# A change to a kernel

A Trainium2 kernel in raw Bass. Each change is traced through the code before it is run; then its result is given, and at the end why.

## The inputs

From the reference program:

~~~python
kernel_name = 'mk_early_fusion_embed_d1_tok_img256_r4_35f27a'
~~~

The reference program's inputs, by name, type and shape:

~~~text
x: float32 [8, 64, 64, 3]
x_txt: int32 [8, 512]
fside_BS_continuous_positions: float32 [8, 512]
L0_tok_fc0_w: float32 [3, 64]
L0_tok_fc0_b: float32 [64]
L0_tok_w1r: float32 [4, 64, 64, 16, 16]
L0_tok_w1i: float32 [4, 64, 64, 16, 16]
L0_tok_w2r: float32 [4, 64, 64, 16, 16]
L0_tok_w2i: float32 [4, 64, 64, 16, 16]
L0_tok_pw_w: float32 [4, 64, 64]
L0_tok_pw_b: float32 [4, 64]
L0_tok_gamma: float32 [4, 64]
L0_tok_beta: float32 [4, 64]
L0_tok_fc1_w: float32 [64, 128]
L0_tok_fc1_b: float32 [128]
L0_tok_fc2_w: float32 [128, 1]
L0_tok_fc2_b: float32 [1]
L0_txt_emb: float32 [64, 64]
L0_txt_locality_shapes: float32 [64, 4]
L0_txt_w1: float32 [128, 64, 7]
L0_txt_b1: float32 [128]
L0_txt_w2: float32 [64, 128, 5]
L0_txt_b2: float32 [64]
L0_txt_w3: float32 [1, 64, 3]
L0_txt_b3: float32 [1]
L0_txt_multiscale_widths: float32 [4]
L0_txt_scale_weights: float32 [4]
L0_attn_A_diag: float32 [64]
L0_attn_G_diag: float32 [64]
L0_attn_dt: float32 [64]
L0_attn_Bmat: float32 [64, 64, 2]
L0_attn_Cmat: float32 [64, 64, 2]
L0_attn_D: float32 [64]
L0_ffn_router_w1: float32 [64, 32]
L0_ffn_router_b1: float32 [32]
L0_ffn_router_w2: float32 [32, 6]
L0_ffn_router_b2: float32 [6]
L0_ffn_expert_w1: float32 [6, 64, 64]
L0_ffn_expert_b1: float32 [6, 64]
L0_ffn_expert_w2: float32 [6, 64, 64]
L0_ffn_expert_b2: float32 [6, 64]
L0_ffn_expert_w3: float32 [6, 64, 64]
L0_ffn_expert_b3: float32 [6, 64]
~~~

## The kernel

This version passes the check below. Parts that the changes do not touch are left out, as marked.

~~~python
from contextlib import ExitStack
import concourse.bass as bass
from concourse import mybir
import numpy as np
F32 = mybir.dt.float32
I32 = mybir.dt.int32
ALU = mybir.AluOpType
ACT = mybir.ActivationFunctionType
AX_X = mybir.AxisListType.X
P = 128
B, BP = 8, 4
X = Y = 64
C = D = 64
LAYERS = 4
KX, KY = 32, 16
PX = X * Y
NPAIR = X // 2
S = 512
ST = S // P
SCALES = 4
L = X + S
TILES = B * L // P
TT = B * ST
T = 32
CH = L // T
E, EP = 6, 3
# ... lines 27 to 44 stand in the diff
            return ctx.enter_context(nc.sbuf_tensor(name, shape, dt))
        def sem(name):
            return ctx.enter_context(nc.semaphore(name))
# ... lines 48 to 57 stand in the diff
        banks = [ctx.enter_context(nc.psum_tensor(f"bank{i}", [P, 512], F32)) for i in range(8)]
        zdram = nc.dram_tensor("zdram", (4, 8, 4, 16, 64), F32).ap()
# ... lines 60 to 77 stand in the diff
        a_in = [sem(f"a_in{i}") for i in range(4)]
# ... lines 79 to 85 stand in the diff
        img_in = sem("img_in")
        ln_dve = sem("ln_dve"); ln_act = sem("ln_act"); tp_mm = sem("tp_mm"); tp_out = sem("tp_out")
        pw_mm = sem("pw_mm"); pw_out = sem("pw_out"); bu_mm = sem("bu_mm"); bu_out = sem("bu_out")
        st_mm = sem("st_mm"); st_out = sem("st_out"); cy_mm = sem("cy_mm"); cy_out = sem("cy_out")
        fx_mm = sem("fx_mm"); fx_out = sem("fx_out"); ao_mm = sem("ao_mm"); ao_out = sem("ao_out")
        tp2_mm = sem("tp2_mm"); tp2_out = sem("tp2_out")
        rh_mm = sem("rh_mm"); rh_act = sem("rh_act"); lg_mm = sem("lg_mm"); gate = sem("gate")
        gate_act = sem("gate_act"); gt_mm = sem("gt_mm"); gt_out = sem("gt_out")
# ... lines 94 to 117 stand in the diff
        sx4 = sx.rearrange("p (g c j) -> p g c j", c=CH, j=T)
        mp = hb1[:, 2 * B * L:2 * B * L + (T + 1) * P].rearrange("p (k n) -> p k n", n=P)
        cy = hb1[:, 14336:14336 + 16 * CH].rearrange("p (g c) -> p g c", c=CH)
# ... lines 121 to 128 left out
        wr1 = wring[:, :, :].rearrange("p a n -> p (a n)")
        lg = wr1[:, 0:216].rearrange("p (t e) -> p t e", e=E)
        pr = wr1[:, 216:432].rearrange("p (t e) -> p t e", e=E)
# ... lines 132 to 142 stand in the diff
            src = banks[4 + ky % 2][:, :].rearrange("p (b k) -> p b k", b=BP)
            for part in range(2):
# ... lines 145 to 150 left out
                eng.wait_ge(s_act, 8 * l + n // 2)
# ... lines 152 to 176 stand in the diff
                def z_read(ky):
                    sp.wait_ge(z_out[ky % 4], 64 * (4 * l + ky // 4 + 1))
                    sp.dma_start(z2[ky % 4], zdram[ky % 4].rearrange("k q (r b) o -> (k q r) (b o)", r=2)
                                 ).then_inc(z_in[ky % 4], 16)
                for ky in range(KY):
                    filled = sp.snap(16 * l + ky + 1)
                    if ky >= 4:
                        used = sp.snap(16 * l + ky - 3)
                        sp.wait_ge(i1_mm, used)
                    sp.wait_ge(zs_ready, filled)
                    for q in range(4):
                        sp.dma_start(zdram[ky % 4, :, q].rearrange("k m o -> m k o"),
                                     zs[ky % 2][32 * q:32 * q + 16, :].rearrange("m (k o) -> m k o", k=8)
# ... lines 190 to 196 stand in the diff
                             stage[0:8, 512 * (4 + b % 2):512 * (5 + b % 2)]).then_inc(img_in, 16)
                sp.wait_ge(img_in, 16 * (b + 1))
            sp.wait_ge(res, 9)
            for b in range(B):
                sp.dma_start(out[b, X:L, :].rearrange("(t p) d -> p t d", p=P),
                             w1t[:, ST * b:ST * (b + 1), :]).then_inc(stored, 16)
                sp.dma_start(out[b, 0:X, :], w1t[64 * (b % 2):64 * (b % 2) + 64, TT + b // 2, :]).then_inc(stored, 16)
            sp.wait_ge(stored, 32 * B)
        @block.gpsimd
        def _(pool):
            for i in range(2):
# ... lines 208 to 225 stand in the diff
            def link(ins):
                links[0] += 1
# ... lines 228 to 237 stand in the diff
                if b >= 2:
# ... lines 239 to 241 left out
                V.tensor_scalar(oh[i][0:64, 3:3 + S], t[0:64, :], c("vocab", slice(0, 64)), None, ALU.is_equal)
                V.tensor_scalar(oh[i][64:128, 2:2 + S], t[64:128, :], c("vocab", slice(64, 128)), None,
                                ALU.is_equal).then_inc(onehot, 1)
# ... lines 245 to 249 left out
            V.tensor_copy(embt[:, ST * (B - 1):ST * B, :],
                          banks[6][:, 0:ST * 68].rearrange("p (t e) -> p t e", e=68)).then_inc(emb_out, 1)
            dve.wait_ge(emb_out, B)
            lp = [embt[:, :, 64 + k] for k in range(4)]
            cen, ph, absw, amp, cxs = tv[:, 0], tv[:, 1], tv[:, 2], tv[:, 3], tv[:, 4]
            rw = [tv[:, 5 + s] for s in range(SCALES)]
            sw2 = tv[:, 10, 0:SCALES]
            link(V.tensor_scalar(tv[:, 9], lp[0], 0.05, None, ALU.mult))
# ... lines 258 to 329 stand in the diff
                dve.wait_ge(bn_mm, l + 1)
                m, v, om, ov = bn[:, 0:1], bn[:, 1:2], banks[0][:, 0:1], banks[0][:, 1:2]
                V.tensor_tensor(bn[:, 2:4], bn[:, 0:2], banks[0][:, 0:2], ALU.add)
                V.tensor_tensor(bn[:, 4:5], m, om, ALU.subtract).then_inc(bn_dve, 1)
# ... lines 334 to 338 left out
                V.tensor_tensor(bn[:, 8:9], bn[:, 5:6], bn[:, 6:7], ALU.add).then_inc(bn_dve, 1)
# ... lines 340 to 342 left out
                V.tensor_tensor(bn[:, 11:12], bn[:, 10:11], lcst[:, 129:130], ALU.mult).then_inc(bn_rs, 1)
                dve.wait_ge(bn_rs, 2 * l + 1)
# ... lines 345 to 350 stand in the diff
                    dve.wait_ge(img_in, 16 * (b - 1))
                V.tensor_scalar(stage[0:8, 512 * (4 + b % 2):512 * (5 + b % 2)], banks[4 + b % 2][0:8, :],
                                c("fc2_b", slice(0, 8)), None, ALU.add).then_inc(ft_ready, 1)
            def layer_norm(src, dst, tmp, k):
# ... lines 355 to 359 left out
                V.tensor_scalar(lnv[:, 3], lnv[:, 2], 1.0 / D, EPS, ALU.mult, ALU.add).then_inc(ln_dve, 1)
                dve.wait_ge(ln_act, k)
                link(V.reciprocal(lnv[:, 5], lnv[:, 4]))
# ... lines 363 to 368 stand in the diff
            link(V.tensor_tensor(o(1), dts, agd[:, 0:1], ALU.mult))
            link(V.tensor_tensor(o(2), agd[:, 1:2], o(1), ALU.subtract))
# ... lines 371 to 382 left out
            lo, hi = slice(0, 64), slice(64, 128)
# ... lines 384 to 387 left out
            V.tensor_scalar(mp[:, 1, 0:64], c("eye2"), o(10), None, ALU.mult)
            V.tensor_scalar(mp[:, 1, 64:128], c("eye2"), o(11), None, ALU.mult)
            V.tensor_scalar(mrow[:, 0:64], c("eye2"), o(12), None, ALU.mult)
            V.tensor_scalar(mrow[:, 64:128], c("eye2"), o(13), None, ALU.mult).then_inc(pw_out, 1)
# ... lines 392 to 397 left out
            link(V.tensor_tensor(w1, un, c("dvec").unsqueeze(1).to_broadcast([P, TILES, D]), ALU.mult))
# ... lines 399 to 439 left out
            for rank in range(2):
                top = (p1, p2)[rank]
                eq, sel, nxt = gv[:, 3 * rank], gv[:, 3 * rank + 1], gv[:, 3 * rank + 2]
# ... lines 443 to 463 left out
            for n in range(9):
                for k in range(EP):
# ... lines 466 to 471 left out
                    V.tensor_tensor(hb3[n % 2][:, 512 * k:512 * (k + 1)], banks[4 + m % 2][:, :],
                                    hb2[n % 2][:, 512 * k:512 * (k + 1)], ALU.mult).then_inc(gb_out, 1)
                dve.wait_ge(e3_mm, n + 1)
                V.tensor_tensor(w1t[:, 4 * n:4 * n + 4, :], banks[6 + n % 2][:, 0:256].rearrange("p (t d) -> p t d", d=D),
                                h2[:, 4 * n:4 * n + 4, :], ALU.add).then_inc(res, 1)
# ... lines 477 to 483 stand in the diff
                act.wait_ge(conv1_mm, b + 1)
                if b >= 2:
                    act.wait_ge(conv2_mm, b - 1)
                A(g1[i][:, 2:2 + S], banks[i][:, :], ACT.Gelu, bias=c("cb1")).then_inc(conv1_act, 1)
# ... lines 488 to 490 left out
                A(g2[i][:, 1:1 + S], banks[2 + i][0:64, :], ACT.Gelu, bias=c("cb2", slice(0, 64))).then_inc(conv2_act, 1)
# ... lines 492 to 508 stand in the diff
                A(hbuf[:, bp, 512 * xg:512 * (xg + 1)], banks[4 + n % 4][:, :], ACT.Identity,
                  bias=c("fc0_b")).then_inc(fc0_act, 1)
# ... lines 511 to 522 stand in the diff
                        ins = A(dst, src, ACT.Copy)
# ... lines 524 to 557 stand in the diff
            for m in range(18):
                act.wait_ge(bu_mm, m + 1)
                A(sx[:, 512 * m:512 * (m + 1)], banks[4 + m % 2][:, :], ACT.Copy, scale=co[:, 0:1]).then_inc(bu_out, 1)
            act.wait_ge(ln_dve, 3)
            A(lnv[:, 4], lnv[:, 3], ACT.Sqrt).then_inc(ln_act, 1)
# ... lines 563 to 573 left out
            for n in range(9):
# ... lines 575 to 581 left out
                for k in range(EP):
# ... lines 583 to 586 left out
                    A(hb2[n % 2][:, 512 * k:512 * (k + 1)], banks[2 + m % 2][:, :], ACT.Relu,
                      bias=c("eb2", lo=k, n=1)).then_inc(e2_act, 1)
# ... lines 589 to 595 stand in the diff
                if b >= 2:
# ... lines 597 to 615 left out
                for st in range(ST):
                    for t in range(3):
# ... lines 618 to 643 stand in the diff
                        pe.wait_ge(h_ready, 16 * l + xp // 2 + 1)
                    if xp >= 2:
                        pe.wait_ge(xt_ready, 32 * l + xp - 1)
# ... lines 647 to 650 left out
                for xp in range(NPAIR):
                    if xp < NPAIR - 1:
                        to_rows(xp + 1)
                    g, half = xp // 2, xp % 2
                    pe.wait_ge(xt_ready, 32 * l + xp + 1)
                    if half == 0 and g >= 2:
# ... lines 657 to 662 stand in the diff
                    if ky >= 2:
                        spectrum_done(pe, l, ky - 1)
                    for bp in range(BP):
# ... lines 666 to 668 left out
                def inverse_x(ky):
# ... lines 670 to 707 stand in the diff
                pe.wait_ge(fc1_act, n + 1)
                if xg == 0 and b >= 2:
# ... lines 710 to 713 left out
            for n in range(64):
                b, xg = n // 8, n % 8
# ... lines 716 to 830 left out
def spectra():
    th = 2 * np.pi / X
    x = np.arange(X)
    ky = np.arange(KY)
    kx = np.concatenate([np.arange(16), np.arange(48, 64)])
    dft_y = np.zeros((2, Y, 2, 2, KY))
# ... lines 837 to 846 left out
    dft_x = fwd.reshape(16, 4, 2, -1).transpose(1, 2, 0, 3).reshape(P, 128)
# ... lines 848 to 851 left out
    idft_y = np.zeros((4, 2, KY, 4, Y))
# ... lines 853 to 857 left out
def kernel(**inputs):
# ... lines 859 to 861 left out
    tk = {k[7:]: v for k, v in a.items() if k.startswith("L0_tok_")}
    tx = {k[7:]: v for k, v in a.items() if k.startswith("L0_txt_")}
# ... lines 864 to 878 stand in the diff
        put("fc0", tk["fc0_w"], 3 * b2, r)
        put("fc0_b", tk["fc0_b"][:, None], r)
# ... lines 881 to 911 left out
    lc = np.zeros((LAYERS, P, 131), f4)
    for b2 in range(2):
        r = slice(64 * b2, 64 * b2 + 64)
        lc[:, r, r] = tk["pw_w"].transpose(0, 2, 1)
# ... lines 916 to 925 stand in the diff
    out = nc.dram_tensor("out", (B, L, D), F32, kind="ExternalOutput").ap()
    build_program(nc, *args, out)
    r = run_bass_kernel_spmd(nc, [arrays], core_ids=[0])
    return r.results[0]["out"]
~~~

## The check

Each version is built for the chip and then run in the instruction-level simulator with its race detector on. The run must end, and the outputs must be finite and agree with the reference within bounds. A version can fail by a data race, a semaphore race, a deadlock, NaN or inf, wrong values, a read of memory that it has not written, or a refusal by the build. The simulator fills memory that was never written with NaN and refuses most reads of bytes that still belong to an earlier tile.

## Change 1, to the kernel above

~~~diff
--- before.py
+++ after.py
@@ -27,18 +27,36 @@
 EPS = 1e-5
 TWO_PI_IN = 2 * np.pi * (1 - 2.0 ** -21)
 NW = 4
-COLS = [("ident", 128), ("dft_y", 64), ("dft_x", 128), ("idft_x", 128), ("idft_y", 256), ("swap", 128),
-        ("fc0", 128), ("fc0_b", 1), ("fc1", 128), ("fc1_b", 1), ("fc2", 15), ("fc2_b", 1),
-        ("cw1", 512), ("cb1", 1), ("cw2", 320), ("cb2", 1), ("cw3", 3), ("cb3", 1), ("emb", 68),
-        ("vocab", 1), ("bytepos", ST), ("widths", SCALES), ("swts", SCALES), ("agd", 3), ("eye2", 64),
-        ("bmat", 256), ("cmat", 128), ("dvec", 64), ("rw1", 32), ("rb1", 1), ("rw2", 6),
-        ("ew1", 384), ("eb1", 3), ("ew2", 384), ("eb2", 3), ("ew3", 192), ("eb3", 64), ("sel", 384)]
-AT, _n = {}, 0
-for _name, _w in COLS:
-    AT[_name] = (_n, _n + _w)
-    _n += _w
-CW = _n
-def build_program(nc, xs, toks, pos, consts, lconst, wspec, out):
+WC = KX * C // 2
+TILES_OF_CONSTANTS = {
+    "main": [("ident", 128), ("dft_y", 64), ("dft_x", 128), ("idft_x", 128), ("idft_y", 256), ("swap", 128),
+             ("fc0", 128), ("fc0_b", 1), ("fc1", 128), ("fc1_b", 1), ("fc2", 15), ("fc2_b", 1)],
+    "text": [("cw1", 512), ("cb1", 1), ("cw2", 320), ("cb2", 1), ("cw3", 3), ("cb3", 1), ("emb", 68),
+             ("vocab", 1), ("bytepos", ST), ("widths", SCALES), ("swts", SCALES)],
+    "tail": [("agd", 3), ("eye2", 64), ("bmat", 256), ("cmat", 128), ("dvec", 64), ("rw1", 32), ("rb1", 1),
+             ("rw2", 6), ("ew1", 384), ("eb1", 3), ("ew2", 384), ("eb2", 3), ("ew3", 192), ("eb3", 64),
+             ("sel", 384)],
+}
+AT, WIDTH = {}, {}
+for _tile, _cols in TILES_OF_CONSTANTS.items():
+    _n = 0
+    for _name, _w in _cols:
+        AT[_name] = (_tile, _n, _n + _w)
+        _n += _w
+    WIDTH[_tile] = _n
+UNITS = 16
+AT_STEP = {}
+for _u in range(4):
+    for _k, _part in enumerate("zurp"):
+        AT_STEP["forward", 8 * _u + 2 * _k + 1] = (_u, _part)
+for _u in range(5):
+    for _k, _part in enumerate(("z", "ur", "p")):
+        AT_STEP["mix", 3 * _u + _k] = (4 + _u, _part)
+for _u in range(7):
+    for _k, _part in enumerate("zurp"):
+        AT_STEP["out", 4 * _u + _k] = (9 + _u, _part)
+AT_STEP["out", 30] = (UNITS, "p")
+def build_program(nc, xs, toks, pos, cmain, ctext, ctail, lconst, wspec, out):
     nc.disable_value_cache = True
     with ExitStack() as ctx:
         def sb(name, shape, dt=F32):
@@ -48,10 +66,20 @@
         hbuf = sb("hbuf", [P, BP, PX])
         abuf = sb("abuf", [P, 16, B * C])
         spec = sb("spec", [P, KY, 2 * KX, B])
-        wring = sb("wring", [P, NW, KX * C])
-        stage = sb("stage", [P, 10 * 512])
+        wring = sb("wring", [P, NW, WC])
+        stage = sb("stage", [P, 6 * 512])
         tok = sb("tok", [P, TILES, D])
-        cst = sb("cst", [P, CW])
+        amps = sb("amps", [P, TT, D])
+        tv = sb("tv", [P, 12, TT])
+        posb = sb("posb", [P, S])
+        xd = sb("xd", [P, S])
+        eb = sb("eb", [P, 2, 1024])
+        rb = sb("rb", [P, 2, 1024])
+        kb = sb("kb", [P, S])
+        basis = sb("basis", [P, S])
+        ampr = sb("ampr", [P, 2, D])
+        fieldt = sb("fieldt", [D, S])
+        cst = sb("cst", [P, WIDTH["main"]])
         lcst = sb("lcst", [P, 131])
         stats = sb("stats", [P, 32, 6])
         bn = sb("bn", [P, 16])
@@ -60,18 +88,27 @@
         xt = [stage[:, 512 * i:512 * (i + 1)] for i in range(2)]
         af = [stage[:, 512 * (2 + i):512 * (3 + i)] for i in range(4)]
         zs = [stage[:, 512 * i:512 * (i + 1)] for i in range(2)]
-        z2 = [stage[0:64, 512 * (2 + i):512 * (3 + i)] for i in range(4)]
-        ys = [stage[:, 512 * (6 + i):512 * (7 + i)] for i in range(4)]
+        NO = 3
+        z2 = [stage[64 * (i % 2):64 * (i % 2) + 64, 512 * (2 + i // 2):512 * (3 + i // 2)] for i in range(4)]
+        NY = 2
+        ys = [stage[:, 512 * (4 + i):512 * (5 + i)] for i in range(NY)]
+        ab1 = abuf[:, :, :].rearrange("p a n -> p (a n)")
+        hb1 = hbuf[:, :, :].rearrange("p a n -> p (a n)")
+        sp1 = spec[:, :, :, :].rearrange("p a b c -> p (a b c)")
+        csts = {"main": cst, "text": ab1[:, 4608:4608 + WIDTH["text"]], "tail": ab1[:, 5632:5632 + WIDTH["tail"]]}
         def c(name, rows=slice(0, P), lo=0, n=None):
-            a, b = AT[name]
-            return cst[rows, a + lo:(b if n is None else a + lo + n)]
+            tile, a, b = AT[name]
+            return csts[tile][rows, a + lo:(b if n is None else a + lo + n)]
         const_in = sem("const_in")
         toks_in = sem("toks_in"); onehot = sem("onehot"); pad0 = sem("pad0")
         conv1_mm = sem("conv1_mm"); conv1_act = sem("conv1_act"); conv2_mm = sem("conv2_mm")
         conv2_act = sem("conv2_act"); ctx_mm = sem("ctx_mm"); emb_mm = sem("emb_mm"); emb_out = sem("emb_out")
         tvec = sem("tvec"); tact = sem("tact")
-        pos_in = sem("pos_in"); zk = sem("zk"); zsq = sem("zsq"); expd = sem("expd"); sind = sem("sind")
-        basis = sem("basis"); field_mm = sem("field_mm"); field_out = sem("field_out"); vch = sem("vch")
+        tail_in = sem("tail_in"); text_in = sem("text_in")
+        pos_in = sem("pos_in"); z_done = sem("z_done"); r_done = sem("r_done"); squared = sem("squared")
+        exp_done = sem("exp_done"); sin_done = sem("sin_done"); product = sem("product"); e_free = sem("e_free")
+        summed = sem("summed"); field_mm = sem("field_mm"); field_sb = sem("field_sb"); field_tr = sem("field_tr")
+        field_out = sem("field_out"); vch = sem("vch"); dstep = sem("dstep"); pstep = sem("pstep")
         x_in = sem("x_in"); fc0_mm = sem("fc0_mm"); h_ready = sem("h_ready"); lc_in = sem("lc_in")
         w_in = [sem(f"w_in{i}") for i in range(NW)]
         t_mm = sem("t_mm"); xt_ready = sem("xt_ready"); f1_mm = sem("f1_mm"); af_ready = sem("af_ready")
@@ -79,7 +116,7 @@
         f2_mm = sem("f2_mm"); s_act = sem("s_act"); s_dve = sem("s_dve"); mix_mm = sem("mix_mm")
         zs_ready = sem("zs_ready"); z_out = [sem(f"z_out{i}") for i in range(4)]
         z_in = [sem(f"z_in{i}") for i in range(4)]
-        i1_mm = sem("i1_mm"); ys_ready = sem("ys_ready"); y_in = [sem(f"y_in{i}") for i in range(4)]
+        i1_mm = sem("i1_mm"); ys_ready = sem("ys_ready"); y_in = [sem(f"y_in{i}") for i in range(NY)]
         o_mm = sem("o_mm"); o_stats = sem("o_stats"); o_act = sem("o_act"); bn_dve = sem("bn_dve")
         bn_mm = sem("bn_mm"); bn_act = sem("bn_act")
         fc1_mm = sem("fc1_mm"); fc1_act = sem("fc1_act"); fc2_mm = sem("fc2_mm"); fc0_act = sem("fc0_act"); bn_rs = sem("bn_rs"); ft_ready = sem("ft_ready")
@@ -94,24 +131,12 @@
         e1_mm = sem("e1_mm"); e1_act = sem("e1_act"); e2_mm = sem("e2_mm"); e2_act = sem("e2_act")
         gb_mm = sem("gb_mm"); gb_out = sem("gb_out"); e3_mm = sem("e3_mm"); res = sem("res")
         stored = sem("stored")
-        ab1 = abuf[:, :, :].rearrange("p a n -> p (a n)")
         toki = ab1[:, 0:1024].bitcast(I32)
         oh = [ab1[:, 1024 + 520 * i:1024 + 520 * (i + 1)] for i in range(2)]
         g1 = [ab1[:, 2064 + 516 * i:2064 + 516 * (i + 1)] for i in range(2)]
         g2 = [ab1[0:64, 3096 + 516 * i:3096 + 516 * (i + 1)] for i in range(2)]
-        sp1 = spec[:, :, :, :].rearrange("p a b c -> p (a b c)")
-        embt = sp1[:, 0:TT * 68].rearrange("p (t e) -> p t e", e=68)
-        amps = sp1[:, TT * 68:TT * 132].rearrange("p (t e) -> p t e", e=64)
-        tv = sp1[:, TT * 132:TT * 132 + 24 * TT].rearrange("p (k t) -> p k t", t=TT)
-        hb1 = hbuf[:, :, :].rearrange("p a n -> p (a n)")
-        posb = hb1[:, 0:1024]
-        xd = [hb1[:, 1024 + 512 * i:1536 + 512 * i] for i in range(2)]
-        zz = [hb1[:, 2048 + 2048 * i:4096 + 2048 * i] for i in range(2)]
-        kk = [hb1[:, 10240 + 2048 * i:12288 + 2048 * i].bitcast(I32) for i in range(2)]
-        rr = [hb1[:, 6144 + 2048 * i:8192 + 2048 * i] for i in range(2)]
-        ex = [hb1[:, 10240 + 2048 * i:12288 + 2048 * i] for i in range(2)]
-        bas = [hb1[:, 14336 + 512 * i:14848 + 512 * i] for i in range(2)]
-        xin = wring[0:6, 0:2, :].rearrange("p a n -> p (a n)")
+        embt = hb1[:, 0:TT * 68].rearrange("p (t e) -> p t e", e=68)
+        xin = [sp1[0:6, PX * i:PX * (i + 1)] for i in range(2)]
         ut = ab1[0:64, 0:B * L]
         utb = ut.rearrange("p (b t) -> p b t", b=B)
         sx = hb1[:, 0:2 * B * L]
@@ -132,11 +157,11 @@
         gv = wr1[:, 432:432 + 216 * 6].rearrange("p (k t e) -> p k t e", k=6, e=E)
         gs = wr1[:, 1728:1728 + 12 * TILES].rearrange("p (k t) -> p k t", t=TILES)
         gates = wr1[:, 2200:2416].rearrange("p (t e) -> p t e", e=E)
-        rh = [wr1[0:33, 2560 + 512 * i:3072 + 512 * i] for i in range(2)]
+        rh = [stage[0:33, 512 * i:512 * (i + 1)] for i in range(2)]
         hb0 = [hb1[:, 1536 * i:1536 * (i + 1)] for i in range(2)]
         hb2 = [hb1[:, 3072 + 1536 * i:3072 + 1536 * (i + 1)] for i in range(2)]
         hb3 = [hb1[:, 6144 + 1536 * i:6144 + 1536 * (i + 1)] for i in range(2)]
-        w1t = wr1[:, 4096:4096 + 2304].rearrange("p (t d) -> p t d", d=D)
+        w1t = tok
         def bc(v, n):
             return v.unsqueeze(2).to_broadcast([P, v.shape[1], n])
         def spectrum_parts(ky):
@@ -152,25 +177,36 @@
         block = ctx.enter_context(nc.Block())
         @block.sync
         def _(sp):
-            sp.dma_start(cst[:, :], consts).then_inc(const_in, 16)
+            sp.dma_start(csts["text"], ctext).then_inc(text_in, 16)
             for b in range(B):
                 if b >= 2:
                     sp.wait_ge(onehot, b - 1)
-                sp.dma_start(toki[:, 512 * (b % 2):512 * (b % 2 + 1)],
-                             toks[b:b + 1, :].to_broadcast([P, S])).then_inc(toks_in, 16)
-                if b < 7:
-                    sp.wait_ge(toks_in, 16 * (b + 1))
-            for b in range(B):
-                if b >= 2:
-                    sp.wait_ge(zk, ST * (b - 1))
-                sp.dma_start(posb[:, 512 * (b % 2):512 * (b % 2 + 1)], pos[b:b + 1, :].to_broadcast([P, S])
-                             ).then_inc(pos_in, 16)
-                sp.wait_ge(pos_in, 16 * (b + 1))
+                sp.dma_start(toki[:, 512 * (b % 2):512 * (b % 2 + 1)], toks[b:b + 1, :].to_broadcast([P, S])
+                             ).then_inc(toks_in, 16)
+                sp.wait_ge(toks_in, 16 * (b + 1))
+                if b == 0:
+                    sp.dma_start(cst[:, :], cmain).then_inc(const_in, 16)
             for bp in range(BP):
-                if bp:
-                    sp.wait_ge(fc0_mm, 8 * bp)
-                sp.dma_start(xin, xs[bp]).then_inc(x_in, 16)
+                if bp >= 2:
+                    sp.wait_ge(fc0_mm, 8 * (bp - 1))
+                sp.dma_start(xin[bp % 2], xs[bp]).then_inc(x_in, 16)
+                sp.wait_ge(x_in, 16 * (bp + 1))
             with sp.Fori(0, LAYERS) as l:
+                def weights(n):
+                    used = sp.snap(32 * l + n + 1)
+                    sp.wait_ge(mix_mm, used)
+                    sp.wait_ge(const_in, 16)
+                    sp.dma_start(wring[:, n % NW, :], wspec[bass.ds(2 * KY * l + n, 1)].rearrange("l p n -> (l p) n")
+                                 ).then_inc(w_in[n % NW], 16)
+                def positions(i):
+                    sp.dma_start(posb[:, :], pos[bass.ds(2 * l + i, 1), :].to_broadcast([P, S])).then_inc(pos_in, 16)
+                started = sp.snap(16 * l + 1)
+                halfway = sp.snap(16 * l + UNITS // 2 - 1)
+                sp.wait_ge(h_ready, started)
+                sp.wait_ge(const_in, 16)
+                positions(0)
+                for n in range(NW):
+                    weights(n)
                 for g in range(16):
                     sp.wait_ge(af_ready, 16 * l + g + 1)
                     sp.dma_start(abuf[g::16, :, :].rearrange("p a n -> p (a n)"), af[g % 4]).then_inc(a_in[g % 4], 16)
@@ -190,7 +226,15 @@
                                      ).then_inc(z_out[ky % 4], 16)
                     if ky:
                         z_read(ky - 1)
+                    for n in range(2 * ky + NW, min(2 * ky + NW + 2, 2 * KY)):
+                        weights(n)
+                    if ky == 7:
+                        sp.wait_ge(z_done, halfway)
+                        sp.wait_ge(const_in, 16)
+                        positions(1)
                 z_read(KY - 1)
+            sp.wait_ge(h_ready, 16 * (LAYERS + 1))
+            sp.dma_start(csts["tail"], ctail).then_inc(tail_in, 16)
             for b in range(B):
                 sp.wait_ge(ft_ready, b + 1)
                 sp.dma_start(tok[64 * (b % 2):64 * (b % 2) + 64, TT + b // 2, :],
@@ -208,18 +252,33 @@
                 nc.gpsimd.memset(oh[i], 0.0)
                 nc.gpsimd.memset(g1[i], 0.0)
                 nc.gpsimd.memset(g2[i], 0.0).then_inc(pad0, 1)
-            with pool.Fori(0, TT, 2) as i:
-                for j in range(2):
-                    pool.wait_ge(zk, i + j + 1)
-                    nc.gpsimd.tensor_tensor(zz[j], zz[j], zz[j], ALU.mult).then_inc(zsq, 1)
+            nc.gpsimd.memset(ampr[:, 0, :], 0.0).then_inc(e_free, 1)
+            nc.gpsimd.memset(ampr[:, 1, :], 0.0).then_inc(summed, 1)
+            nc.gpsimd.memset(basis[:, :], 0.0).then_inc(field_mm, 1)
+            pool.wait_ge(tvec, 1)
+            G = nc.gpsimd.tensor_tensor
             with pool.Fori(0, LAYERS) as l:
-                for ky in range(KY):
-                    if ky == NW:
+                def unit_sum(m):
+                    e, t = eb[:, m % 2, :], m // 2
+                    pool.wait_ge(product, 16 * l + m + 1)
+                    if m % 2 == 0:
+                        pool.wait_ge(field_mm, 8 * l + t + 1)
+                        G(basis[:, :], e[:, 0:S], e[:, S:2 * S], ALU.add).then_inc(e_free, 1)
+                        nc.gpsimd.tensor_copy(ampr[:, t % 2, :], amps[:, bass.ds(8 * l + t, 1), :].rearrange("p a d -> p (a d)")
+                                              ).then_inc(pstep, 1)
+                    else:
+                        G(e[:, 0:S], e[:, 0:S], e[:, S:2 * S], ALU.add).then_inc(pstep, 1)
+                        pool.wait_ge(pstep, 16 * l + 2 * t + 2)
+                        G(basis[:, :], basis[:, :], e[:, 0:S], ALU.add).then_inc(summed, 1)
+                for m in range(UNITS):
+                    pool.wait_ge(z_done, 16 * l + m + 1)
+                    G(eb[:, m % 2, :], eb[:, m % 2, :], eb[:, m % 2, :], ALU.mult).then_inc(squared, 1)
+                    if m == NW:
                         pool.wait_ge(h_ready, 16 * l + 16)
                         pool.dma_start(lcst[:, :], lconst[bass.ds(l, 1)].rearrange("l p n -> (l p) n")).then_inc(lc_in, 16)
-                    pool.wait_ge(mix_mm, 16 * l + ky + 1)
-                    pool.dma_start(wring[:, ky % NW, :], wspec[bass.ds(KY * l + ky, 1)].rearrange("l p n -> (l p) n")
-                                   ).then_inc(w_in[ky % NW], 16)
+                    if m:
+                        unit_sum(m - 1)
+                unit_sum(UNITS - 1)
         @block.vector
         def _(dve):
             links = [0]
@@ -228,10 +287,8 @@
                 ins.then_inc(vch, 1)
                 dve.wait_ge(vch, links[0])
             V = nc.vector
-            dve.wait_ge(const_in, 16)
+            dve.wait_ge(text_in, 16)
             dve.wait_ge(pad0, 2)
-            im = c("cmat", slice(64, 128), lo=64, n=64)
-            link(V.tensor_scalar(im, im, -1.0, None, ALU.mult))
             for b in range(B):
                 i = b % 2
                 dve.wait_ge(toks_in, 16 * (b + 1))
@@ -258,72 +315,81 @@
             link(V.tensor_tensor(cen.rearrange("p (b t) -> p b t", t=ST), tv[:, 9].rearrange("p (b t) -> p b t", t=ST),
                                  c("bytepos").unsqueeze(1).to_broadcast([P, B, ST]), ALU.add))
             link(V.tensor_scalar(ph, lp[3], 0.5, 0.25, ALU.mult, ALU.add))
-            link(V.tensor_scalar(tv[:, 11], lp[1], -1.0, None, ALU.mult))
-            link(V.tensor_tensor(absw, lp[1], tv[:, 11], ALU.max))
+            link(V.tensor_scalar(tv[:, 9], lp[1], -1.0, None, ALU.mult))
+            link(V.tensor_tensor(absw, lp[1], tv[:, 9], ALU.max))
             for s in range(SCALES):
                 link(V.tensor_scalar(rw[s], absw, c("widths", lo=s, n=1), EPS, ALU.mult, ALU.add))
                 link(V.reciprocal(rw[s], rw[s]))
             link(V.tensor_tensor(sw2, c("swts"), c("swts"), ALU.mult))
             dve.wait_ge(tact, 2)
-            link(V.tensor_tensor(amp, cxs, tv[:, 13], ALU.mult))
-            link(V.tensor_tensor(amps, embt[:, :, 0:D], bc(amp, D), ALU.mult))
-            V.tensor_copy(tv[:, 14], amp).then_inc(tvec, 1)
-            def product(i):
-                j = i % 2
-                dve.wait_ge(sind, i + 1)
-                for s in range(SCALES):
-                    q = slice(512 * s, 512 * (s + 1))
-                    ins = V.scalar_tensor_tensor(out=ex[j][:, q], in0=ex[j][:, q], scalar=sw2[:, s:s + 1],
-                                                 in1=rr[j][:, q], op0=ALU.mult, op1=ALU.mult)
-                link(ins)
-                link(V.tensor_tensor(ex[j][:, 0:1024], ex[j][:, 0:1024], ex[j][:, 1024:2048], ALU.add))
-                if i >= 2:
-                    dve.wait_ge(field_mm, i - 1)
-                V.tensor_tensor(bas[j], ex[j][:, 0:512], ex[j][:, 512:1024], ALU.add).then_inc(basis, 1)
-            def field(b):
-                dve.wait_ge(field_mm, ST * (b + 1))
-                for pt in range(ST):
-                    ins = V.tensor_copy(tok[:, ST * b + pt, :], banks[4 + pt][:, 0:D])
-                ins.then_inc(field_out, 1)
-            for i in range(TT):
-                b, st, j = i // ST, i % ST, i % 2
-                if st == 0:
-                    dve.wait_ge(pos_in, 16 * (b + 1))
-                link(V.tensor_scalar(xd[j], posb[:, 512 * (b % 2):512 * (b % 2 + 1)], cen[:, i:i + 1], None, ALU.subtract))
-                if i >= 2:
-                    dve.wait_ge(expd, i - 1)
-                for s in range(SCALES):
-                    ins = V.tensor_scalar(zz[j][:, 512 * s:512 * (s + 1)], xd[j], rw[s][:, i:i + 1], None, ALU.mult)
-                link(ins)
-                link(V.tensor_scalar(rr[j], zz[j], ph[:, i:i + 1], None, ALU.add))
-                link(V.tensor_copy(kk[j], rr[j]))
-                V.tensor_tensor(rr[j], rr[j], kk[j], ALU.subtract).then_inc(zk, 1)
-                dve.wait_ge(zk, i + 1)
-                if i >= 1:
-                    product(i - 1)
-                    if st == 0:
-                        field(b - 1)
-            product(TT - 1)
-            field(B - 1)
+            link(V.tensor_tensor(amp, cxs, tv[:, 11], ALU.mult))
+            link(V.tensor_tensor(amps[:, :, :], embt[:, :, 0:D], bc(amp, D), ALU.mult))
+            V.tensor_copy(tv[:, 9], amp).then_inc(tvec, 1)
+            CHAINED = 56
+            def basis_part(l, stage_name, step, chained):
+                m, part = AT_STEP.get((stage_name, step), (0, ""))
+                t, e, r = m // 2, eb[:, m % 2, :], rb[:, m % 2, :]
+                def chain(ins):
+                    chained[0] += 1
+                    ins.then_inc(dstep, 1)
+                    dve.wait_ge(dstep, CHAINED * l + chained[0])
+                def of_byte(v):
+                    return v[:, bass.ds(8 * l + t, 1)]
+                if "z" in part:
+                    if m % 2 == 0:
+                        dve.wait_ge(e_free, 8 * l + m // 2 + 1)
+                        if m % 8 == 0:
+                            dve.wait_ge(pos_in, 32 * l + 16 * (t // ST) + 16)
+                        chain(V.tensor_scalar(xd[:, :], posb[:, :], of_byte(cen), None, ALU.subtract))
+                    else:
+                        dve.wait_ge(summed, 8 * l + m // 2 + 1)
+                    for k in range(2):
+                        ins = V.tensor_scalar(e[:, S * k:S * (k + 1)], xd[:, :], of_byte(rw[2 * (m % 2) + k]), None, ALU.mult)
+                    ins.then_inc(z_done, 1)
+                if "u" in part:
+                    for k in range(2):
+                        ins = V.tensor_scalar(r[:, S * k:S * (k + 1)], xd[:, :], of_byte(rw[2 * (m % 2) + k]), of_byte(ph),
+                                              ALU.mult, ALU.add)
+                    chain(ins)
+                if "r" in part:
+                    for k in range(2):
+                        rk = r[:, S * k:S * (k + 1)]
+                        chain(V.tensor_copy(kb[:, :].bitcast(I32), rk))
+                        ins = V.tensor_tensor(rk, rk, kb[:, :].bitcast(I32), ALU.subtract)
+                    ins.then_inc(r_done, 1)
+                if "p" in part and m:
+                    e, r = eb[:, (m - 1) % 2, :], rb[:, (m - 1) % 2, :]
+                    dve.wait_ge(exp_done, 16 * l + m)
+                    dve.wait_ge(sin_done, 16 * l + m)
+                    for k in range(2):
+                        s = 2 * ((m - 1) % 2) + k
+                        ins = V.scalar_tensor_tensor(out=e[:, S * k:S * (k + 1)], in0=e[:, S * k:S * (k + 1)],
+                                                     scalar=sw2[:, s:s + 1], in1=r[:, S * k:S * (k + 1)],
+                                                     op0=ALU.mult, op1=ALU.mult)
+                    ins.then_inc(product, 1)
             with dve.Fori(0, LAYERS) as l:
+                chained = [0]
                 for xp in range(NPAIR):
                     dve.wait_ge(t_mm, 32 * l + xp + 1)
                     if xp >= 2:
                         dve.wait_ge(f1_mm, 32 * l + xp - 1)
                     V.tensor_copy(xt[xp % 2], banks[xp % 2][:, :]).then_inc(xt_ready, 1)
+                    basis_part(l, "forward", xp, chained)
                 for ky in range(0, KY, 2):
                     dve.wait_ge(f2_mm, 16 * l + ky + 1)
                     for dst, src in spectrum_parts(ky):
                         ins = V.tensor_copy(dst, src)
                     ins.then_inc(s_dve, 1)
                 for ky in range(KY):
-                    dve.wait_ge(mix_mm, 16 * l + NW + ky + 1)
+                    dve.wait_ge(mix_mm, 32 * l + NW + 2 * ky + 2)
                     if ky >= 2:
                         dve.wait_ge(z_out[(ky - 2) % 4], 64 * (4 * l + (ky - 2) // 4 + 1))
                     V.tensor_copy(zs[ky % 2], banks[ky % 2][:, :]).then_inc(zs_ready, 1)
+                    basis_part(l, "mix", ky, chained)
                 for q in range(32):
                     dve.wait_ge(o_act, 32 * l + q + 1)
                     V.bn_stats(stats[:, q, :], hbuf[:, q % BP, 512 * (q // BP):512 * (q // BP + 1)]).then_inc(o_stats, 1)
+                    basis_part(l, "out", q, chained)
                 dve.wait_ge(o_stats, 32 * l + 32)
                 V.memset(bn[:, 4:5], 0.0)
                 V.bn_aggr(bn[:, 0:2], stats[:, :, :]).then_inc(bn_dve, 1)
@@ -345,6 +411,7 @@
                 V.tensor_tensor(bn[:, 12:13], bn[:, 11:12], bn[:, 7:8], ALU.mult).then_inc(bn_rs, 1)
                 dve.wait_ge(bn_rs, 2 * l + 2)
                 V.tensor_tensor(bn[:, 13:14], lcst[:, 130:131], bn[:, 12:13], ALU.subtract).then_inc(bn_dve, 1)
+                assert chained[0] == CHAINED
             for b in range(B):
                 dve.wait_ge(fc2_mm, 8 * (b + 1))
                 if b >= 2:
@@ -363,6 +430,9 @@
                 V.tensor_tensor(dst, dst, bc(lnv[:, 5], D), ALU.mult).then_inc(ln_dve, 1)
                 dve.wait_ge(ln_dve, 2 * (k - 1))
             agd = c("agd")
+            dve.wait_ge(tail_in, 16)
+            im = c("cmat", slice(64, 128), lo=64, n=64)
+            link(V.tensor_scalar(im, im, -1.0, None, ALU.mult))
             o = lambda i: co[:, i:i + 1]
             dve.wait_ge(ln_act, 1)
             dts = o(0)
@@ -477,7 +547,7 @@
         @block.scalar
         def _(act):
             A = nc.scalar.activation
-            act.wait_ge(const_in, 16)
+            act.wait_ge(text_in, 16)
             act.wait_ge(pad0, 2)
             for b in range(B):
                 i = b % 2
@@ -492,17 +562,8 @@
             act.wait_ge(ctx_mm, B)
             act.wait_ge(emb_out, B)
             A(tv[:, 4], banks[7][:, 0:TT], ACT.Sigmoid, bias=c("cb3")).then_inc(tact, 1)
-            A(tv[:, 13], embt[:, :, 66], ACT.Sigmoid).then_inc(tact, 1)
+            A(tv[:, 11], embt[:, :, 66], ACT.Sigmoid).then_inc(tact, 1)
             act.wait_ge(tvec, 1)
-            for i in range(TT):
-                j = i % 2
-                act.wait_ge(zsq, i + 1)
-                if i >= 2:
-                    act.wait_ge(basis, i - 1)
-                A(ex[j], zz[j], ACT.Exp, scale=-0.5).then_inc(expd, 1)
-                act.wait_ge(zk, i + 1)
-                A(rr[j], rr[j], ACT.Sin, scale=TWO_PI_IN).then_inc(sind, 1)
-            act.wait_ge(field_out, B)
             for n in range(32):
                 xg, bp = n % 8, n // 8
                 act.wait_ge(fc0_mm, n + 1)
@@ -511,12 +572,29 @@
             act.wait_ge(fc0_act, 32)
             nc.scalar.copy(bn[:, 14:15], c("fc0_b")).then_inc(h_ready, 16)
             nc.scalar.copy(bn[:, 15:16], c("fc0_b")).then_inc(mix_mm, NW)
+            def basis_part(l, stage_name, step):
+                m, part = AT_STEP.get((stage_name, step), (0, ""))
+                if "r" in part:
+                    act.wait_ge(squared, 16 * l + m + 1)
+                    A(eb[:, m % 2, :], eb[:, m % 2, :], ACT.Exp, scale=-0.5).then_inc(exp_done, 1)
+                if "p" in part and m < UNITS:
+                    act.wait_ge(r_done, 16 * l + m + 1)
+                    A(rb[:, m % 2, :], rb[:, m % 2, :], ACT.Sin, scale=TWO_PI_IN).then_inc(sin_done, 1)
+            def field_down(l, i):
+                act.wait_ge(field_mm, 8 * l + 4 * i + 5)
+                A(fieldt[:, :], banks[7][0:64, :], ACT.Copy).then_inc(field_sb, 1)
+            def field_tokens(l, i):
+                act.wait_ge(field_tr, 2 * l + i + 1)
+                A(tok[:, bass.ds(8 * l + 4 * i, ST), :], banks[7][:, 0:ST * D].rearrange("p (t d) -> p t d", d=D),
+                  ACT.Copy).then_inc(field_out, 1)
             with act.Fori(0, LAYERS) as l:
                 for g in range(16):
                     act.wait_ge(f1_mm, 32 * l + 2 * g + 2)
                     if g >= 4:
                         act.wait_ge(a_in[g % 4], 16 * (4 * l + g // 4))
                     A(af[g % 4], banks[2 + g % 2][:, :], ACT.Copy).then_inc(af_ready, 1)
+                    for xp in (2 * g, 2 * g + 1):
+                        basis_part(l, "forward", xp)
                 for ky in range(1, KY, 2):
                     act.wait_ge(f2_mm, 16 * l + ky + 1)
                     for dst, src in spectrum_parts(ky):
@@ -524,34 +602,44 @@
                     ins.then_inc(s_act, 1)
                 def y_move(ky):
                     act.wait_ge(ys_ready, 16 * l + ky + 1)
-                    act.dma_start(abuf[ky::16, :, :].rearrange("p a n -> p (a n)"), ys[ky % 4]).then_inc(y_in[ky % 4], 16)
+                    act.dma_start(abuf[ky::16, :, :].rearrange("p a n -> p (a n)"), ys[ky % NY]).then_inc(y_in[ky % NY], 16)
                 for ky in range(KY):
                     act.wait_ge(i1_mm, 16 * l + ky + 1)
-                    if ky >= 4:
-                        act.wait_ge(y_in[ky % 4], 16 * (4 * l + ky // 4))
-                    A(ys[ky % 4], banks[2 + ky % 2][:, :], ACT.Copy).then_inc(ys_ready, 1)
+                    if ky >= NY:
+                        act.wait_ge(y_in[ky % NY], 16 * (KY // NY * l + ky // NY))
+                    A(ys[ky % NY], banks[2 + ky % 2][:, :], ACT.Copy).then_inc(ys_ready, 1)
                     if ky:
                         y_move(ky - 1)
+                    basis_part(l, "mix", ky)
                 y_move(KY - 1)
                 act.wait_ge(lc_in, 16 * (l + 1))
                 for q in range(32):
                     xg, bp = q // BP, q % BP
                     act.wait_ge(o_mm, 32 * l + q + 1)
-                    A(hbuf[:, bp, 512 * xg:512 * (xg + 1)], banks[4 + q % 4][:, :], ACT.Identity,
+                    A(hbuf[:, bp, 512 * xg:512 * (xg + 1)], banks[4 + q % NO][:, :], ACT.Identity,
                       bias=lcst[:, 128:129]).then_inc(o_act, 1)
+                    basis_part(l, "out", q)
+                    if q == 5:
+                        field_down(l, 0)
+                    if q == 12:
+                        field_tokens(l, 0)
                 act.wait_ge(bn_dve, 6 * l + 4)
                 A(bn[:, 9:10], bn[:, 8:9], ACT.Sqrt).then_inc(bn_act, 1)
+                field_down(l, 1)
                 act.wait_ge(bn_dve, 6 * l + 6)
                 act.wait_ge(o_act, 32 * l + 32)
                 for g in range(16):
                     px = hbuf[:, :, 256 * g:256 * (g + 1)]
                     A(px, px, ACT.Gelu, scale=bn[:, 11:12], bias=bn[:, 13:14]).then_inc(h_ready, 1)
+                    if g == 2:
+                        field_tokens(l, 1)
             for n in range(64):
                 act.wait_ge(fc1_mm, n + 1)
                 if n >= 4:
                     act.wait_ge(fc2_mm, n - 3)
                 A(stage[:, 512 * (n % 4):512 * (n % 4 + 1)], banks[n % 4][:, :], ACT.Gelu, bias=c("fc1_b")).then_inc(fc1_act, 1)
             act.wait_ge(fc1_mm, 64)
+            act.wait_ge(tail_in, 16)
             A(co[:, 0:1], c("agd", lo=2, n=1), ACT.Sigmoid).then_inc(ln_act, 1)
             act.wait_ge(ln_dve, 1)
             A(lnv[:, 4], lnv[:, 3], ACT.Sqrt).then_inc(ln_act, 1)
@@ -589,7 +677,7 @@
         @block.tensor
         def _(pe):
             mm, tr = nc.tensor.matmul, nc.tensor.transpose
-            pe.wait_ge(const_in, 16)
+            pe.wait_ge(text_in, 16)
             for b in range(B):
                 i = b % 2
                 pe.wait_ge(onehot, b + 1)
@@ -618,26 +706,30 @@
                         ins = mm(banks[7][:, ST * b + st:ST * b + st + 1], g2[i][:, P * st + t:P * st + t + P],
                                  c("cw3", slice(0, 64), lo=t, n=1), start=(t == 0), stop=(t == 2))
                 ins.then_inc(ctx_mm, 1)
-            pe.wait_ge(tvec, 1)
-            pe.wait_ge(tact, 2)
-            for i in range(TT):
-                b, st = i // ST, i % ST
-                pe.wait_ge(basis, i + 1)
-                if st == 0 and b:
-                    pe.wait_ge(field_out, b)
-                for pt in range(ST):
-                    ins = mm(banks[4 + pt][:, 0:D], bas[i % 2][:, P * pt:P * (pt + 1)], amps[:, i, :],
-                             start=(st == 0), stop=(st == ST - 1))
-                ins.then_inc(field_mm, 1)
-            pe.wait_ge(field_out, B)
+            pe.wait_ge(const_in, 16)
             for n in range(32):
                 xg, bp = n % 8, n // 8
                 if xg == 0:
                     pe.wait_ge(x_in, 16 * (bp + 1))
                 if n >= 4:
                     pe.wait_ge(fc0_act, n - 3)
-                mm(banks[4 + n % 4][:, :], c("fc0", slice(0, 6)), xin[:, 512 * xg:512 * (xg + 1)],
+                mm(banks[4 + n % 4][:, :], c("fc0", slice(0, 6)), xin[bp % 2][:, 512 * xg:512 * (xg + 1)],
                    start=True, stop=True).then_inc(fc0_mm, 1)
+            def field(l, t):
+                pe.wait_ge(summed, 8 * l + t + 2)
+                if t == ST:
+                    pe.wait_ge(field_out, 2 * l + 1)
+                mm(banks[7][0:D, :], ampr[:, t % 2, :], basis[:, :], start=(t % ST == 0), stop=(t % ST == ST - 1)
+                   ).then_inc(field_mm, 1)
+            def field_transpose(l, i):
+                pe.wait_ge(field_sb, 2 * l + i + 1)
+                for pt in range(ST):
+                    ins = tr(banks[7][:, D * pt:D * (pt + 1)], fieldt[:, P * pt:P * (pt + 1)], c("ident", slice(0, D), n=D))
+                ins.then_inc(field_tr, 1)
+            def basis_part(l, stage_name, step):
+                m, part = AT_STEP.get((stage_name, step), (0, ""))
+                if "p" in part and m < UNITS and m % 2 and m >= 3:
+                    field(l, (m - 3) // 2)
             with pe.Fori(0, LAYERS) as l:
                 def to_rows(xp):
                     if xp % 2 == 0:
@@ -657,6 +749,7 @@
                         pe.wait_ge(af_ready, 16 * l + g - 1)
                     mm(banks[2 + g % 2][64 * half:64 * half + 64, :], c("dft_y"), xt[xp % 2],
                        start=True, stop=True).then_inc(f1_mm, 1)
+                    basis_part(l, "forward", xp)
                 for i in range(4):
                     pe.wait_ge(a_in[i], 64 * (l + 1))
                 for ky in range(KY):
@@ -670,38 +763,47 @@
                     pe.wait_ge(z_in[ky % 4], 16 * (4 * l + ky // 4 + 1))
                     if ky >= 2:
                         pe.wait_ge(ys_ready, 16 * l + ky - 1)
-                    mm(banks[2 + ky % 2][:, :], c("idft_x", slice(0, 64)), z2[ky % 4],
+                    mm(banks[2 + ky % 2][:, :], c("idft_x", slice(64 * (ky % 2), 64 * (ky % 2) + 64)), z2[ky % 4],
                        start=True, stop=True).then_inc(i1_mm, 1)
                 LAG = 3
                 for ky in range(KY + LAG):
                     if ky < KY:
-                        pe.wait_ge(w_in[ky % NW], 16 * (4 * l + ky // NW + 1))
                         spectrum_done(pe, l, ky + 1)
                         if ky >= 2:
                             pe.wait_ge(zs_ready, 16 * l + ky - 1)
-                        for k in range(8):
-                            for q in range(4):
-                                kx = 8 * q + k
-                                ins = mm(banks[ky % 2][32 * q:32 * q + 16, 64 * k:64 * (k + 1)],
-                                         spec[:, ky, 2 * kx:2 * kx + 2, :].rearrange("p r b -> p (r b)"),
-                                         wring[:, ky % NW, C * kx:C * (kx + 1)], start=True, stop=True)
-                        ins.then_inc(mix_mm, 1)
+                        for half in range(2):
+                            n = 2 * ky + half
+                            pe.wait_ge(w_in[n % NW], 16 * (2 * KY // NW * l + n // NW + 1))
+                            for k in range(4 * half, 4 * half + 4):
+                                for q in range(4):
+                                    kx = 8 * q + k
+                                    ins = mm(banks[ky % 2][32 * q:32 * q + 16, 64 * k:64 * (k + 1)],
+                                             spec[:, ky, 2 * kx:2 * kx + 2, :].rearrange("p r b -> p (r b)"),
+                                             wring[:, n % NW, C * (4 * (k % 4) + q):C * (4 * (k % 4) + q + 1)],
+                                             start=True, stop=True)
+                            ins.then_inc(mix_mm, 1)
+                        basis_part(l, "mix", ky)
                     if ky >= LAG:
                         inverse_x(ky - LAG)
                 pe.wait_ge(lc_in, 16 * (l + 1))
-                for i in range(4):
-                    pe.wait_ge(y_in[i], 64 * (l + 1))
+                for i in range(NY):
+                    pe.wait_ge(y_in[i], 16 * KY // NY * (l + 1))
                 for q in range(32):
                     xg, bp = q // BP, q % BP
-                    if q >= 4:
-                        pe.wait_ge(o_act, 32 * l + q - 3)
-                    mm(banks[4 + q % 4][:, :], lcst[:, 0:P], hbuf[:, bp, 512 * xg:512 * (xg + 1)], start=True, stop=False)
+                    if q >= NO:
+                        pe.wait_ge(o_act, 32 * l + q - NO + 1)
+                    mm(banks[4 + q % NO][:, :], lcst[:, 0:P], hbuf[:, bp, 512 * xg:512 * (xg + 1)], start=True, stop=False)
                     for h in range(2):
-                        ins = mm(banks[4 + q % 4][:, 256 * h:256 * (h + 1)], abuf[:, 2 * xg + h, P * bp:P * (bp + 1)],
+                        ins = mm(banks[4 + q % NO][:, 256 * h:256 * (h + 1)], abuf[:, 2 * xg + h, P * bp:P * (bp + 1)],
                                  c("idft_y"), start=False, stop=(h == 1))
                     ins.then_inc(o_mm, 1)
+                    basis_part(l, "out", q)
+                    if q == 8:
+                        field_transpose(l, 0)
                 pe.wait_ge(bn_dve, 6 * l + 1)
                 mm(banks[0][:, 0:2], c("swap"), bn[:, 0:2], start=True, stop=True).then_inc(bn_mm, 1)
+                field(l, 2 * ST - 1)
+                field_transpose(l, 1)
             pe.wait_ge(h_ready, 16 * (LAYERS + 1))
             def head2(n):
                 b, xg = n // 8, n % 8
@@ -864,15 +966,16 @@
     at = {k[8:]: v for k, v in a.items() if k.startswith("L0_attn_")}
     ff = {k[7:]: v for k, v in a.items() if k.startswith("L0_ffn_")}
     f4 = np.float32
-    cst = np.zeros((P, CW), f4)
+    csts = {tile: np.zeros((P, w), f4) for tile, w in WIDTH.items()}
     def put(name, v, row=0, col=0):
         v = v.reshape(v.shape[0], -1)
-        lo = AT[name][0] + col
-        cst[row:row + v.shape[0], lo:lo + v.shape[1]] = v
+        tile, lo, _ = AT[name]
+        lo += col
+        csts[tile][row:row + v.shape[0], lo:lo + v.shape[1]] = v
     dft_y, dft_x, idft_x, idft_y = spectra()
     put("ident", np.eye(P, dtype=f4))
     put("dft_y", dft_y.astype(f4)); put("dft_x", dft_x.astype(f4))
-    put("idft_x", idft_x.astype(f4)); put("idft_y", idft_y.astype(f4))
+    put("idft_x", np.tile(idft_x, (2, 1)).astype(f4)); put("idft_y", idft_y.astype(f4))
     put("swap", np.roll(np.eye(P, dtype=f4), 64, axis=0))
     for b2 in range(2):
         r = 64 * b2
@@ -916,10 +1019,11 @@
         lc[:, r, 128], lc[:, r, 129], lc[:, r, 130] = tk["pw_b"], tk["gamma"], tk["beta"]
     wre = np.concatenate([tk["w1r"], tk["w2r"]], 3)
     wim = np.concatenate([tk["w1i"], tk["w2i"]], 3)
-    ws = np.stack([wre, wim], 1).transpose(0, 5, 1, 2, 4, 3).reshape(LAYERS * KY, P, KX * C)
+    ws = np.stack([wre, wim], 1).transpose(0, 5, 1, 2, 4, 3).reshape(LAYERS * KY, P, 4, 2, 4, C)
+    ws = ws.transpose(0, 3, 1, 4, 2, 5).reshape(LAYERS * KY * 2, P, WC)
     xs = a["x"].reshape(BP, 2, PX, 3).transpose(0, 1, 3, 2).reshape(BP, 6, PX)
     arrays = {"xs": xs, "toks": a["x_txt"], "pos": a["fside_BS_continuous_positions"],
-              "consts": cst, "lconst": lc, "wspec": ws}
+              "cmain": csts["main"], "ctext": csts["text"], "ctail": csts["tail"], "lconst": lc, "wspec": ws}
     arrays = {k: np.ascontiguousarray(v) for k, v in arrays.items()}
     nc = bacc.Bacc("TRN2", target_bir_lowering=False, num_devices=1)
     args = [nc.dram_tensor(k, v.shape, mybir.dt.from_np(v.dtype), kind="ExternalInput").ap() for k, v in arrays.items()]
~~~

### Trace

1. The diff, hunk by hunk.
 - Constants split into `main` (own tile), `text` and `tail` (views of `abuf`); `AT_STEP` spreads 16 basis units over three layer stages.
 - Allocation: `wring` halves, `stage` shrinks to 6*512, and `amps`, `tv`, `posb`, `xd`, `eb`, `rb`, `kb`, `basis`, `ampr`, `fieldt` are new.
 - Views: `z2`, `ys` (NY = 2), `embt` in `hbuf`, `xin` in `spec`, `rh` in `stage`, `w1t = tok`.
 - Sync: text, tokens, main, x; weights and positions inside the loop; tail afterwards.
 - Pool: squares and sums per unit; the weight DMAs move to sync.
 - Vector: `basis_part` at each step, replacing the text loop.
 - Scalar: exp/sin per step, `field_down`, `field_tokens`.
 - Tensor: the waits on `tvec`, `tact`, `field_out` go; `field` and `field_transpose` use bank 7; out matmuls use banks 4 to 6 (NO = 3); mixing goes by halves.
 - Host: arrays match the new tiles.

2. Space, in bytes per partition. `hbuf` 65536, `abuf` 32768, `spec` 32768, `wring` 16384, `stage` 12288: 159744. `tok` 9216 and `amps` 8192: 177152. `tv` 1536, `posb` and `xd` 4096, `eb` and `rb` 16384: 199168. `kb`, `basis`, `fieldt` 6144 and `ampr` 512: 205824. `cst` is 1106 columns, 4424; `lcst` 524, `stats` 768, `bn` 64: 211604. The Trainium skill (SBUF) leaves about 208 KiB. It fits by about 1,200 bytes.

3. Are the constant views inside `abuf`? `text` is 919 columns from 4608, ending at 5527. `tail` is 1968 columns from 5632, ending at 7600 of 8192. `ut` ends at 4608. The forward stage overwrites `text`, but `sw2`, `cen`, `rw` are already in `tv`. Tail is loaded after `sp.wait_ge(h_ready, 16 * (LAYERS + 1))`, when the last out matmuls are done. Some other views (old lines 121 to 128) are left out, so overlaps with those cannot be checked.

4. `embt` lies in `hbuf` columns 0 to 2175. Does fc0 overwrite it too soon? The scalar fc0 activations follow `act.wait_ge(tvec, 1)`, incremented after the linked product that reads `embt`. That closes the SBUF side.

5. The token-to-fc0 boundary on the tensor engine. After the last `ins.then_inc(ctx_mm, 1)`, the new code has `pe.wait_ge(const_in, 16)`, then for n = 0 `pe.wait_ge(x_in, 16)`, then matmuls into `banks[4 + n % 4]`. For n = 0, 1, 2, 3 these are banks 4, 5, 6, 7. `if n >= 4: pe.wait_ge(fc0_act, n - 3)` guards only from n = 4.
 Who still reads bank 7? The scalar engine does `act.wait_ge(ctx_mm, B)`, `act.wait_ge(emb_out, B)`, then `A(tv[:, 4], banks[7][:, 0:TT], ACT.Sigmoid, ...).then_inc(tact, 1)`. That read starts only after the last ctx matmul, and its completion is announced by `tact`.
 Among the removed lines were `pe.wait_ge(tvec, 1)` and `pe.wait_ge(tact, 2)`, besides `field_out`.

6. Can `x_in` or `const_in` order them indirectly? Sync issues x after eight token loads, which wait on `onehot` up to 6 and on `toks_in`; `const_in` follows token load 0. None follows the sigmoid. `onehot` comes from the vector engine before `emb_out` finishes. The scalar work that the tensor engine may have waited on in left-out conv lines precedes the sigmoid in scalar program order. The sigmoid needs `ctx_mm` = 8, after which only printed tensor lines run before n = 3. So the bank 7 write of n = 3 with `start=True` and the sigmoid's read have no ordering.
 Bank 6 looks alike: the vector engine's last copy reads `banks[6][:, 0:ST * 68]` and increments `emb_out`, and no printed tensor line waits for `emb_out` = B before n = 2. The Trainium skill (PSUM) says that a TensorE write and another engine's access to one bank and quadrant at once collide, with no arbitration. This is a race.

7. Weight ring, first trips. `mix_mm` starts at NW = 4 by the scalar copy. `weights(0)` waits for 1, and `weights(4)` waits for 5, which the first half-matmul group supplies. The slot is then free. The tensor wait `16 * (8 * l + n // 4 + 1)` counts eight loads per slot per layer. This closes.

8. Basis counts. `e_free` starts at 1 and `summed` at 1, from the pool memsets; unit 0 waits for `e_free` 1 and unit 1 for `summed` 1. The sum of unit 0 waits for `field_mm` 1, also from a memset. `field(l, 0)` at forward step 31 waits for `summed` 2, supplied by unit 1's sum. Chained links are 8 for the differences, 16 for u, 32 for kb: 56 = `CHAINED`. These close.

9. The field's PSUM bank in the out stage. Unit 9 + u has its "p" at step 4u + 3. Unit 9 gives t = 3 at q = 3; unit 11 gives t = (11 - 3) // 2 = 4 at q = 11. There `field` runs `if t == ST: pe.wait_ge(field_out, 2 * l + 1)` before the tensor engine can go on to q = 12.
 `field_out` is incremented by `field_tokens(l, 0)`, which the scalar engine reaches under `if q == 12`, after `act.wait_ge(o_mm, 32 * l + q + 1)`, 13 in layer 0. `o_mm` = 13 is incremented by the q = 12 matmul, behind the blocked wait. The transpose at q = 8 is done, but the copy-out is placed too late by one step. The two engines wait on each other in layer 0; this is a deadlock for certain once that point is reached.

10. Remaining places. `z2` on partitions 64 to 127 for odd `ky` meets `idft_x` rows 64 to 127, tiled by the host. `y_in` with NY = 2 counts eight moves per slot per layer, 128, which `16 * KY // NY` equals. The new pool operands are all SBUF. These close.

11. Weighing. There are two faults: the unordered reuse of banks 6 and 7 before the first layer, and the cycle at q = 11 in layer 0. The first is met earlier in the run and lacks ordering on every schedule, so a race detector is expected to report it before the out stage is reached. The second would end the run if the detector let the first by. The forecast is a data race, with deadlock next.

Verdict before the run: it fails with a data race (chance of passing: 3 in 100).

### Result

The version failed with a data race.

~~~text
PsumBankConflict: PSUM bank conflict (core 0): PE WRITE(bank6) and the earlier DVE READ(bank6) both use PSUM bank 6, partitions 0-31, and nothing orders them: the earlier instruction is DVE instruction #24 and engine PE is only synchronized with DVE instructions through #23.
Prior Instruction I-1521 : DVE TensorCopy wait:S[emb_mm]>=8 out=[dt.float32@hbuf_set+1904:[[16384, 128], [1, 272]]] in=[dt.float32@bank6_set:[[512, 128], [1, 272]]]  update:S[emb_out]++1
Current Instruction I-6228 :  PE Matmult out=[dt.float32@bank6_set:[[512, 128], [1, 512]]] in=[dt.float32@spec_set+1024:[[8192, 6], [1, 512]], dt.float32@cst_set+832:[[1106, 6], [1, 128]]] start_tensor_calc=True stop_tensor_calc=True tile_size=(32, 128) tile_position=(0, 0)  update:S[fc0_mm]++1
~~~

## Trying a fix

Step 6 found it: DVE instruction #24 is the copy that reads `bank6` and raises `emb_out` to 8; the PE write is fc0 matmul n = 2. The sigmoid on `banks[7]` lacks a wait likewise (step 5). The cycle of step 9 is mended too, at scalar q = 11.

~~~diff
--- before.py
+++ after.py
@@ -622,5 +622,5 @@
                     if q == 5:
                         field_down(l, 0)
-                    if q == 12:
+                    if q == 11:
                         field_tokens(l, 0)
                 act.wait_ge(bn_dve, 6 * l + 4)
@@ -708,4 +708,6 @@
                 ins.then_inc(ctx_mm, 1)
             pe.wait_ge(const_in, 16)
+            pe.wait_ge(emb_out, B)
+            pe.wait_ge(tact, 2)
             for n in range(32):
                 xg, bp = n % 8, n // 8
~~~

Neither new wait needs a later tensor instruction, so they order both bank reads before fc0 without a cycle. At q = 11 the scalar engine needs `o_mm` = 12 and the q = 8 transpose, both issued before `field(l, 4)` blocks, so `field_out` arrives. Ring, basis and `y_in` counts close on recount. The remaining risk is in left-out tail lines, where the views `rh`, `w1t` and the tail constants moved. Chance of passing: 70 in 100.

The patched version failed with a data race.

~~~text
RaceCondition: Single-core race (core 0)
WRITE(kb) without proper synchronization with prior op READ(kb) which is DVE instruction #54, but this WRITE is only synchronized with DVE instructions through #53.
Prior Instruction I-1703 : DVE TensorTensor wait:S[dstep]>=R[DVE_tmp_1700] out=[dt.float32@rb_set:[[2048, 128], [1, 512]]] in=[dt.float32@rb_set:[[2048, 128], [1, 512]], dt.int32@kb_set:[[512, 128], [1, 512]]] op=AluOpType.subtract 
Current Instruction I-1704 : DVE TensorCopy out=[dt.int32@kb_set:[[512, 128], [1, 512]]] in=[dt.float32@rb_set+512:[[2048, 128], [1, 512]]]  update:S[dstep]++1
~~~

### A second try, on top of the first

The first fault is gone; another that it hid now shows, in code the first try left alone. Under `if "r" in part:` both halves of a unit share `kb`. At k = 0 the copy is chained, but the subtract, DVE instruction #54, reads `kb` with no `dstep` increment. The k = 1 copy (`rb_set+512`) overwrites `kb` at once, and the last wait reached only #53. The change added this reuse of one scratch tile. The repair chains the k = 0 subtract, which keeps one `kb`; a second tile would need 2048 bytes where step 2 leaves about 1,200. The k = 1 subtract is covered before the next unit's copy, through `t_mm`, `mix_mm` or the scalar engine's `r_done` wait. Sixteen more links make 8 + 16 + 48 = 72, so `CHAINED` follows.

~~~diff
--- before.py
+++ after.py
@@ -326,5 +326,5 @@
             link(V.tensor_tensor(amps[:, :, :], embt[:, :, 0:D], bc(amp, D), ALU.mult))
             V.tensor_copy(tv[:, 9], amp).then_inc(tvec, 1)
-            CHAINED = 56
+            CHAINED = 72
             def basis_part(l, stage_name, step, chained):
                 m, part = AT_STEP.get((stage_name, step), (0, ""))
@@ -357,4 +357,6 @@
                         chain(V.tensor_copy(kb[:, :].bitcast(I32), rk))
                         ins = V.tensor_tensor(rk, rk, kb[:, :].bitcast(I32), ALU.subtract)
+                        if k == 0:
+                            chain(ins)
                     ins.then_inc(r_done, 1)
                 if "p" in part and m:
~~~

The k = 1 copy now waits for the subtract that reads `kb`. The other reuses on one engine close: `xd` by the chained u, `eb` and `rb` by `e_free` or `summed`, `basis` by `field_mm`, and the pool's in-place sum by `pstep`. The build's assertion checks the 72. The risk left is a later fault, most likely where left-out tail lines use `rh` in `stage` or `w1t` in `tok`. Chance of passing: 72 in 100.

The patched version passed the check.

The run confirms the patches together; no hunk was run alone, and the patched version was not run on a chip. They cure the races with real waits. `pe.wait_ge(emb_out, B)` is spare, because the scalar engine waits for `emb_out` before it raises `tact`. Given up are the overlap of fc0's first matmuls with the last embedding copy and both sigmoids and the back-to-back issue of a unit's two `kb` rounds. Moving the token copy to q = 11 keeps the interleaving.

## Why change 1 failed

Two rules decide the case. The first is from the first message: accesses of two engines to one PSUM bank and quadrant need an order. Before the change `pe.wait_ge(tvec, 1)` gave it for bank 6, since DVE raises `tvec` after `dve.wait_ge(emb_out, B)`, and `pe.wait_ge(tact, 2)` covered the sigmoid's read of bank 7.

The second is from the next message: for the check, program order on the vector engine does not order a write after an earlier read; a wait that reaches that read, or an explicit drain, is needed. Before the change `kk` had two buffers, used in turn with one conversion per byte, and `dve.wait_ge(zk, i + 1)` reached each subtract before the buffer was written again.

A chip would be exposed to the first: the Trainium skill's PSUM page says that a TensorE write and a VectorE read on one bank and quadrant at once raise an error, and that the read mostly gets wrong data. Whether they overlap in time was not run. For `kb` no run shows a wrong value.

The trace in hindsight. Steps 5 and 6 decided the first result. The message names bank 6 alone; the bank 7 read is unordered by the same lines. Recounts agree on 211604 bytes, 919 and 1968 columns and 128 per `y_in` slot. Step 8 counted 56 links rightly but tested the number, not whether each reuse of `kb` had a link; the patched version has 72. Step 11 says "There are two faults", which is false for this check: the unchained rewrite of `kb` is a third, and no step names it. Step 9's cycle holds by the code, and since the first race stopped the run and the try moved the copy-out to q = 11, the cycle was never run.

To carry over. When a block is moved and its waits go with it, list what those waits also ordered for the code that followed, in particular the last reads of each PSUM bank which the next matmuls rewrite without a wait on their first trips. When scratch buffers are cut to one, check each rewrite against the last read as well, even on one engine.
